# A change to a kernel

A Trainium2 kernel in Tile. Each change is traced through the code before it is run; then its result is given, and at the end why.

## The inputs

From the reference program:

~~~python
kernel_name = 'mk_perceiver_d4_seqx_r4_4fa2cb'
~~~

The reference program's inputs, by name, type and shape:

~~~text
x: float32 [2, 256, 256]
ctx_1024: float32 [2, 4096, 256]
mask_BxS2_ik0: int32 [2, 4096]
L0_xattn_q_w: float32 [256, 256]
L0_xattn_q_b: float32 [256]
L0_xattn_k_w: float32 [256, 256]
L0_xattn_k_b: float32 [256]
L0_xattn_v_w: float32 [256, 256]
L0_xattn_v_b: float32 [256]
L0_attn_w_down_q: float32 [128, 256]
L0_attn_w_down_kv: float32 [128, 256]
L0_attn_w_up_q: float32 [1024, 128]
L0_attn_w_up_k: float32 [1024, 128]
L0_attn_w_up_v: float32 [1024, 128]
L0_attn_w_out: float32 [256, 1024]
L0_attn_ln_scale: float32 [256]
L0_attn_ln_bias: float32 [256]
L0_ffn_w1: float32 [1024, 256]
L0_ffn_conv_w: float32 [1024, 1, 3]
L0_ffn_conv_b: float32 [1024]
L0_ffn_w2: float32 [256, 1024]
L1_xattn_Wq: float32 [256, 256]
L1_xattn_Wk: float32 [256, 256]
L1_xattn_Wv: float32 [256, 256]
L1_xattn_Wo: float32 [256, 256]
L1_attn_Wq: float32 [256, 256]
L1_attn_Wk: float32 [256, 256]
L1_attn_Wv: float32 [256, 256]
L1_attn_Wu: float32 [256, 256]
L1_attn_bu: float32 [256]
L1_ffn_gate_w: float32 [256, 16]
L1_ffn_gate_b: float32 [16]
L1_ffn_shared_wg: float32 [256, 128]
L1_ffn_shared_wu: float32 [256, 128]
L1_ffn_shared_wd: float32 [128, 256]
L1_ffn_experts_wg: float32 [16, 256, 128]
L1_ffn_experts_wu: float32 [16, 256, 128]
L1_ffn_experts_wd: float32 [16, 128, 256]
L2_attn_norm_w: float32 [256]
L2_attn_Wq: float32 [256, 1024]
L2_attn_Wkv: float32 [256, 2048]
L2_attn_Wout: float32 [1024, 256]
L2_attn_Wg: float32 [256, 16]
L2_ffn_W_r: float32 [256, 256]
L2_ffn_W_k: float32 [256, 256]
L2_ffn_W_v: float32 [256, 256]
L2_ffn_mu_r: float32 [256]
L2_ffn_mu_k: float32 [256]
L3_xattn_Wq: float32 [256, 256]
L3_xattn_Wk: float32 [256, 256]
L3_xattn_Wv: float32 [256, 256]
L3_xattn_Wp: float32 [256, 256]
L3_xattn_focusing_factor: float32 []
L3_attn_Wqkv: float32 [256, 768]
L3_attn_bqkv: float32 [768]
L3_attn_Wout: float32 [256, 256]
L3_attn_bout: float32 [256]
L3_ffn_wqkv: float32 [2, 256, 1536]
L3_ffn_q_scale: float32 [2, 64]
L3_ffn_k_scale: float32 [2, 64]
L3_ffn_wo: float32 [2, 512, 256]
L3_ffn_ln_g: float32 [2, 256]
L3_ffn_ln_b: float32 [2, 256]
L3_ffn_w1: float32 [2, 256, 1364]
L3_ffn_b1: float32 [2, 1364]
L3_ffn_w2: float32 [2, 682, 256]
L3_ffn_b2: float32 [2, 256]
~~~

## The kernel

This version passes the check below. Parts that the changes do not touch are left out, as marked.

~~~python
# ... lines 1 to 3 stand in the diff
import concourse.tile as tile
from concourse import mybir
from concourse.masks import make_identity
F32 = mybir.dt.float32
BF16 = mybir.dt.bfloat16
I32 = mybir.dt.int32
AF = mybir.ActivationFunctionType
ALU = mybir.AluOpType
AX = mybir.AxisListType
P = 128
NB = 2
S = 256
T = NB * S
NT = T // P
D = 256
ND = D // P
NK = 4096
KC = 512
NKC = NK // KC
H = 16
DH = D // H
HP = 32
NC16 = H * HP // P
NHALF = NC16 // 2
VH = DH + 1
VW = (H - 1) * VH + HP
NG = P // HP
HID = 682
# ... lines 32 to 37 stand in the diff
VECTORS = {
    "L0x_qb": (4,), "L0x_kb": (4,), "L0x_vb": (4,), "row16": (4,), "row17": (4,),
    "L0a_g": (2,), "L0a_b": (2,), "L0f_cw": (8, 3), "L0f_cb": (8,),
    "L1a_ob": (2,), "L1f_gb": (16,),
    "L2a_wg": (2, 16), "L2a_nw": (2,), "L2f_mur": (2,), "L2f_muk": (2,),
    "L3x_ff": (1,), "L3a_qb": (4,), "L3a_kb": (4,), "L3a_vb": (256,), "L3a_ob": (2,),
    **{
        f"L3f{i}_{n}": shape
        for i in range(2)
        for n, shape in (("b1", (2, 6)), ("b2", (2,)), ("lg", (2,)), ("lb", (2,)), ("scales", (4,)))
# ... lines 48 to 51 left out
class Net:
    def __init__(self, tc, ctx, ins, out):
        self.tc, self.nc, self.ins, self.out = tc, tc.nc, ins, out
        self.psum, self.temp, self.bufs = None, None, {}
# ... lines 56 to 59 left out
        self.small = pool("small", bufs=6)
        self.constants()
    @contextmanager
    def banks(self, mm=2, sc=2, acc=2):
        assert mm + 2 * sc + acc <= 8
        with self.tc.tile_pool(name="psum", space=bass.MemoryType.PSUM, reuse_waits="tile") as pool:
            before = self.psum, self.bufs
            self.psum, self.bufs = pool, dict(mm=mm, sc=sc, acc=acc)
            yield
            self.psum, self.bufs = before
    @contextmanager
    def stage(self):
        with self.banks(), self.tc.tile_pool(name="temp", bufs=2, reuse_waits="tile") as self.temp:
            yield
    def bank(self, tag, name):
        shape = [P, 2, 512] if tag == "sc" else [P, 512]
        return self.psum.tile(shape, F32, tag=tag, name=name, bufs=self.bufs[tag])
    def mm(self, name="mm"):
        return self.bank("mm", name)
    def sc(self, name="sc"):
        return self.bank("sc", name)
    def acc(self, name="acc"):
# ... lines 82 to 89 stand in the diff
    def load(self, *names):
        nc = self.nc
        t = self.weights.tile([P, 2048], F32, tag="w", name=f"w_{names[0]}")
        at, parts = 0, []
        for name in names:
            src = self.ins[name]
            n = int(np.prod(src.shape[1:]))
            letters = "abcde"[: len(src.shape) - 1]
            flat = src
            view = t[:, at : at + n]
            if len(letters) > 1:
                flat = src.rearrange(f"p {' '.join(letters)} -> p ({' '.join(letters)})")
                sizes = {c: s for c, s in zip(letters, src.shape[1:])}
# ... lines 103 to 124 left out
    def constants(self):
# ... lines 126 to 129 left out
        self.vectors = c([P, sum(int(np.prod(v)) for v in VECTORS.values())], "vectors")
# ... lines 131 to 134 left out
        self.ones = c([P, P], "ones")
        nc.gpsimd.memset(self.ones, 1.0)
        self.share = c([P, P], "share")
        nc.gpsimd.memset(self.share, 1.0 / D)
        self.eps5 = c([P, 1], "eps5")
        nc.gpsimd.memset(self.eps5, 1e-5)
# ... lines 141 to 146 stand in the diff
        part = self.small.tile(shape, BF16, tag=f"part{x.shape[1:]}", name="part", bufs=2)
        rest = self.small.tile(shape, F32, tag=f"rest{x.shape[1:]}", name="rest", bufs=2)
        for i in range(2):
            of = rest if i else x
            nc.vector.tensor_copy(part, of)
            nc.vector.tensor_copy(outs[:, i, ..., :n], part)
            nc.vector.tensor_tensor(rest, of, part, ALU.subtract)
        nc.vector.tensor_copy(outs[:, 2, ..., :n], rest)
    def inverses(self, a, ps=None):
        ps = self.mm("sums") if ps is None else ps
        for qt in range(2):
            self.matmuls(ps[:, qt * NG : (qt + 1) * NG], [(a[:, qt * P : (qt + 1) * P], self.den)])
        r = self.small.tile([P, 2, NG], F32, tag="inverses", name="inverses", bufs=2)
        self.nc.vector.reciprocal(r, ps[:, : 2 * NG].rearrange("p (q g) -> p q g", g=NG))
        return r
    def to_heads(self, r, ps=None):
        ps = self.mm("den") if ps is None else ps
        for qt in range(2):
# ... lines 165 to 173 left out
    def copy(self, out, in_):
        self.nc.any.tensor_copy(out, in_)
# ... lines 176 to 208 left out
        ps = self.acc("rstd_ps")
# ... lines 210 to 238 left out
    def project(self, w, chunks, m):
        ps = self.mm("proj")
        self.matmuls(ps, [(w[:, d, m * P : (m + 1) * P], c) for d, c in enumerate(chunks)])
        return ps
    def add_projection(self, x, w, chunks, bias=None, more=(), pool=None):
# ... lines 244 to 256 left out
    def self_attention(self, work, qT, kT, v_of, oT, mask=None, causal=False, gates=None, before=None, negated=None):
        nc = self.nc
        HR = P // 2
        items = [(c, b, qt) for c in range(qT.shape[1]) for b in range(NB) for qt in range(2)]
        state, pTs, os = {}, {}, {}
        def scores(n):
            c, b, qt = items[n]
            nk = (qt + 1) * P if causal else S
            q0 = b * S + qt * P
            sc = self.sc("scores")
            for j in range(2):
                rows = slice(j * HR, (j + 1) * HR)
                nc.tensor.matmul(
                    sc[:, j, :nk],
                    lhsT=qT[rows, c, q0 : q0 + P],
                    rhs=kT[rows, c, b * S : b * S + nk],
                    start=True,
                    stop=True,
                )
            top = self.sm(2, name="top")
            p = work.tile([P, 2, S], F32, tag="p", name="p", bufs=5)
            if mask is None:
                nc.vector.tensor_reduce(top, sc[:, :, :nk], AX.X, ALU.max, negate=True)
            else:
                for j in range(2):
                    nc.vector.tensor_tensor_reduce(
                        p[:, j, :nk],
                        sc[:, j, :nk],
                        mask[:, qt, :nk],
                        -1.0 if negated is None else negated(b * 2 + qt, c * 2 + j),
                        -NEG,
                        ALU.add,
                        ALU.min,
                        top[:, j : j + 1],
                    )
            r = self.sm(2, name="r")
            for j in range(2):
                nc.scalar.activation(
                    p[:, j, :nk],
                    sc[:, j, :nk] if mask is None else p[:, j, :nk],
                    AF.Exp,
                    bias=top[:, j : j + 1],
                    scale=1.0 if mask is None else -1.0,
                    accum_out=r[:, j : j + 1],
                )
            state[n] = p, r
# ... lines 303 to 311 left out
        def transpose(n):
            c, b, qt = items[n]
            p, _ = state.pop(n)
# ... lines 315 to 321 left out
            to = pTs[c, b][:, :, :nkt, qt * P : (qt + 1) * P]
# ... lines 323 to 326 left out
        def weigh(n):
            c, b, _ = items[n]
            o, pT = self.acc("o"), pTs.pop((c, b))
            for j in range(2):
                for kt in range(2):
                    q0 = kt * P if causal else 0
                    nc.tensor.matmul(
                        o[j * HR : (j + 1) * HR, q0:S],
                        lhsT=v_of(b * 2 + kt, c * 2 + j),
                        rhs=pT[:, j, kt, q0:],
                        start=kt == 0,
                        stop=kt == 1,
                    )
            nc.vector.tensor_copy(oT[:, c, b * S : (b + 1) * S], o[:, :S])
# ... lines 341 to 355 left out
    def context_attention(self, x, q_bias, k_bias, v_bias, wq, wk, values, layer, alive=None, block=None):
        tc = self.tc
        by_program = {mybir.EngineType.PE, mybir.EngineType.DVE, mybir.EngineType.Activation}
        with tc.tile_pool(name="xa", bufs=1, reuse_waits="tile") as big, tc.tile_pool(name="xa_ctx", bufs=2, reuse_waits="tile") as cpool:
            a = ContextAttention(self, layer, big, cpool, (wk, k_bias), v_bias)
            if layer == 0:
                self.nc.sync.dma_start(out=self.vectors, in_=self.ins["vectors"])
                self.context_constants()
                self.focus = Focus(self)
            a.wv, wo = values()
            if block is not None:
                with tc.manual_schedule(engines={mybir.EngineType.PE}), self.stage():
                    x = block(x, a.begin(3))
            with tc.manual_schedule(engines=by_program):
                return self.attend_to_context(a, x, q_bias, wq, wo, alive)
    def attend_to_context(self, a, x, q_bias, wq, wo, alive):
        tc = self.tc
        with self.stage():
            norm = self.center(self.halves(x))
            if not a.begun:
                a.beginning = a.begin(2)
# ... lines 377 to 383 stand in the diff
        ):
            a.attend(vpool, ppool, fpool)
        with self.stage():
            return a.give_back(x, wo)
    def context_constants(self):
        nc, const = self.nc, self.const
        c = lambda shape, name, dtype=F32: const.tile(shape, dtype, name=name, tag=name)
        NR = NB * NKC
        self.den = c([P, NG], "den")
        nc.vector.tensor_copy(self.den, self.ident.rearrange("p (g r) -> p g r", r=HP)[:, :, DH])
        self.key_masks = self.tc.dram_tile([2, NR, KC], F32, name="key_masks")
        with self.tc.tile_pool(name="mask", bufs=1, reuse_waits="tile") as tmp:
            mi = tmp.tile([NR, KC], I32, name="mask_i", tag="mask_i")
# ... lines 397 to 405 left out
    def find_alive(self):
# ... lines 407 to 409 left out
        for b in range(NB):
            for sign, base in ((1, -b * NKC), (-1, b * NKC + NKC - 1)):
                nc.gpsimd.affine_select(
# ... lines 413 to 416 left out
                    fill=0.0,
# ... lines 418 to 421 left out
        ps = self.mm("alive_ps")
# ... lines 423 to 435 left out
    def quantize_tokens(self, work, out, src, rows):
        nc = self.nc
        scale, inverse = self.sm(rows, name="scale"), self.sm(rows, name="inverse")
        nc.vector.tensor_reduce(scale, src, AX.X, ALU.max, apply_absolute_value=True)
# ... lines 440 to 444 left out
        for r in range(rows):
            of = scale[:, r : r + 1], inverse[:, r : r + 1]
            to = None if out is None else out[:, r, :]
            more.append(self.quantize(work, to, src[:, r, :], *of, -128.0, 127.0, nc.vector))
        return more
    def quantize_weights(self, work, w, total, n, engine):
        nc = self.nc
        ps = self.mm("w_mean")
# ... lines 453 to 457 left out
        for at in range(0, 2048, 1024):
            part = w[:, at : at + 1024]
# ... lines 460 to 470 left out
    def from_tokens(self, outs, src, n, more=None):
        for m in range(0, n, 4):
            k = min(4, n - m)
            ps = self.mm("feat_ps")
            for i in range(k):
                at, to = slice((m + i) * P, (m + i + 1) * P), ps[:, i * P : (i + 1) * P]
# ... lines 477 to 481 left out
def run(steps, n=None):
    for _ in steps if n is None else zip(range(n), steps):
        pass
class Focus:
    def __init__(self, net):
        self.net, self.nc = net, net.nc
        const, nc = net.const, net.nc
        src = net.ins["L3x_wk"]
        self.wk = const.tile(list(src.shape), F32, name="f_wk", tag="f_wk")
# ... lines 491 to 498 left out
        self.kc = [const.tile([P, ND, D + 1], F32, name=f"kc{b}", tag=f"kc{b}") for b in range(NB)]
    def magnitudes(self, pool, y, total, t, ps, scales=(1.0, -0.01)):
# ... lines 501 to 505 left out
    def weigh(self, y, total, factor):
        nc = self.nc
        top, norm = (self.net.sm(NT, name=n, tag=n) for n in ("f_top", "f_norm"))
        nc.scalar.activation(y, y, AF.Ln, bias=self.eps)
        ready = self.net.sm(1, name="ready", tag="ready")
        nc.scalar.activation(ready, self.eps, AF.Exp)
        nc.gpsimd.tensor_scalar(y, y, self.power[:, 0:1], 1.0, ALU.mult, ALU.mult)
        yield
        nc.vector.tensor_reduce(top, y, AX.X, ALU.max, negate=True)
        yield
        for t in range(NT):
            nc.scalar.activation(
                y[:, t, :], y[:, t, :], AF.Exp, bias=top[:, t : t + 1], accum_out=norm[:, t : t + 1]
            )
            if t % 2:
                yield
        nc.vector.tensor_tensor(factor, total[:, 0, :], total[:, 1, :], ALU.add)
        nc.vector.tensor_scalar(factor, factor, 1.0 / D, 1e-6, ALU.mult, ALU.add)
        nc.vector.reciprocal(norm, norm)
        nc.vector.tensor_tensor(factor, factor, norm, ALU.mult)
# ... lines 526 to 553 left out
        nc, net = self.nc, self.net
# ... lines 555 to 577 left out
    def start(self, b, pool):
        self.b, self.pool, self.chunks, self.ctx, self.weighing, self.taken = b, pool, [], [], [], []
        self.loads = iter([(kc, i) for kc in range(NKC) for i in range(2)])
        self.tokens = pool.tile([P, NT, D + 1], F32, name="f_tok", tag="f_tok", bufs=1)
# ... lines 582 to 584 left out
    def load(self):
        KH = KC // 2
        kc, i = next(self.loads, (None, None))
        if kc is None:
            return
        ctx = self.pool.tile([P, ND, KH], F32, name="f_ctx", tag="f_ctx", bufs=2)
# ... lines 591 to 593 left out
        kc = next(self.token_loads, None)
# ... lines 595 to 597 left out
    def project(self, kc, first, n=1):
        net, nc = self.net, self.nc
        if first == 0:
            y = self.pool.tile([P, NT, D], F32, name="fy", tag="fy", bufs=3)
            total = net.sm(2, NT, name="f_total", tag="f_total")
            factor = net.sm(NT, name="f_factor", tag="f_factor")
            self.chunks.append((y, total, factor))
            self.weighing.append(self.weigh(y, total, factor))
            if kc == 0:
                self.load_tokens()
        ps = net.mm("f_ps")
        y, total, factor = self.chunks[kc]
        for i in range(n):
            t = first + i
            if t % 2 == 0:
# ... lines 613 to 638 stand in the diff
    PER = 16
    LAG = 2
    KEY_TILES = 14
    VALUE_TILES = 11
    def __init__(self, net, layer, big, cpool, keys, v_bias):
        self.net, self.nc, self.layer, self.cpool = net, net.nc, layer, cpool
        (self.wk, self.k_bias), self.v_bias = keys, v_bias
        tile = lambda shape, name: big.tile(shape, F32, name=f"xa_{name}", tag=name)
        self.queries = tile([P, NB, NC16, S], "q")
# ... lines 648 to 656 left out
        self.mx, self.weights, self.values, self.value_ctx, self.key_ctx = {}, {}, {}, {}, []
        self.key_loads = iter([(b, kc) for b, _ in self.UNITS for kc in range(0, NKC, 2)])
        self.value_loads = iter([(b, kc, k2) for b in range(NB) for kc in range(NKC) for k2 in range(2)])
        self.load_keys_ctx()
    def fill_key_tiles(self, first, last):
        for t in self.key_tiles[first:last]:
            self.nc.scalar.copy(t, self.net.ones[:, 0:1].to_broadcast([P, KC]))
    def begin(self, n):
        self.begun = n
        if self.layer > 0:
# ... lines 667 to 673 stand in the diff
        by_batch = lambda ap: ap.rearrange("p (b s) -> p b s", b=NB)
        self.q_bias, self.alive = q_bias, alive
        pair = net.sc("q_ps")
        chunks = net.mm("q_ps"), net.mm("q_ps"), pair[:, 0], pair[:, 1]
        def project(c, copied=True):
            net.matmuls(chunks[c], [(wq[:, d, c * P : (c + 1) * P], of) for d, of in enumerate(norm.chunks)])
            if copied:
                nc.scalar.copy(self.queries[:, :, c], by_batch(chunks[c]))
        project(0, copied=False)
        net.measure(norm)
        project(1)
        project(2)
        ps = net.widen(norm.rstd)
# ... lines 687 to 691 left out
    def add_bias(self, engine, b, c):
        of, bias = self.queries[:, b, c], self.q_bias[:, c : c + 1]
# ... lines 694 to 702 left out
    def give_back(self, x, wo):
        new = self.net.new_x()
        for m in range(ND):
            ps = self.net.mm("proj")
            for b in range(NB):
                self.net.matmuls(
                    ps[:, b * S : (b + 1) * S],
                    [(wo[:, c, m * P : (m + 1) * P], self.q[b * NC16 + c]) for c in range(NC16)],
                )
# ... lines 712 to 757 stand in the diff
                self.weighings.setdefault(g + behind, []).append(kc)
            logs.add(g + 1)
# ... lines 760 to 808 stand in the diff
                at += 1
# ... lines 810 to 816 stand in the diff
        focus = net.focus
        self.vpool, self.ppool = vpool, ppool
        for _ in range(4):
            self.load_values_ctx()
        focus.start(self.layer, fpool)
        fills = self.plan()
        n = len(self.UNITS)
# ... lines 824 to 854 stand in the diff
        b, kc = next(self.key_loads, (None, None))
        if b is None:
            return
        pair = []
        for i in range(2):
            ctx = self.cpool.tile([P, ND, KC], F32, name=f"ctx_k{i}", tag=f"ctx_k{i}", bufs=1)
# ... lines 861 to 888 stand in the diff
            mask = net.key_masks[self.layer, b * NKC + kc + i]
            nc.sync.dma_start(out=rows[:, DH + 1], in_=mask.unsqueeze(0).to_broadcast([NG, KC]))
            for g in range(NG):
                at = i * HR + g * DH
                nc.sync.dma_start(out=k[g * HP : g * HP + DH, :], in_=dense[at : at + DH, :])
    def load_values_ctx(self):
        b, kc, k2 = next(self.value_loads, (None, None, None))
        if b is None:
            return
        KH = KC // 2
# ... lines 899 to 926 stand in the diff
        nc.vector.tensor_tensor(out, self.weighed, self.net.to_heads(self.inverses), ALU.mult)
# ... lines 928 to 939 stand in the diff
            rows = slice(i * HP, (i + 1) * HP)
            nc.tensor.matmul(
                banks[i],
                lhsT=self.q[u][rows, qt * P : (qt + 1) * P],
                rhs=k[rows, :],
# ... lines 945 to 956 stand in the diff
        k = self.key_tiles[(u * NKC + kc) % self.KEY_TILES]
        banks, parts = self.net.four("s2")
        for kk in range(2):
            at = slice((2 * k2 + kk) * P, (2 * k2 + kk + 1) * P)
            for i in range(NG):
                rows = slice(i * HP, (i + 1) * HP)
                nc.tensor.matmul(
                    banks[i][:, kk * S : (kk + 1) * S],
                    lhsT=k[rows, at],
                    rhs=self.q[u][rows, :],
                    start=True,
                    stop=True,
                )
        self.weights[u, n] = p = self.ppool.tile([P, NG, 2 * S], F32, name="p", tag="p", bufs=2)
        for i, sc in parts:
            nc.scalar.activation(p[:, i : i + sc.shape[1], :], sc, AF.Exp, scale=DH**-0.5)
    def weigh(self, u, n):
# ... lines 974 to 995 stand in the diff
    return net.context_attention(x, qb, kb, vb, wq, wk, lambda: net.load("L0x_wv", "L0x_wo"), 0)
def l0_attn(net, x):
    nc, tc = net.nc, net.tc
    wdq, wdkv, wuv = net.load("L0a_wdq", "L0a_wdkv", "L0a_wuv")
    wuq, wuqs = net.load("L0a_wuq", "L0a_wuqs")
# ... lines 1001 to 1004 left out
    net.measure(norm, again=net.eps5)
    NCH = 8
    with tc.tile_pool(name="l0a", bufs=1, reuse_waits="tile") as big, tc.tile_pool(name="l0a_w", bufs=2, reuse_waits="tile") as work:
        cos, sin = net.vec("rope_cos", big), net.vec("rope_sin", big)
        lat, downs = [], (wdq, wdkv)
        bias = net.acc("beta_ps")
# ... lines 1011 to 1016 left out
        for i, ps in enumerate(made):
# ... lines 1018 to 1045 left out
        net.quantized = [net.load("L0f_w1"), net.load("L0f_w2")]
        totals = []
        def add_up(c):
            if c >= NCH - 2:
                totals.append(big.tile([P, 1], F32, name=f"w_abs{c}", tag=f"w_abs{c}"))
                w = net.quantized[c - NCH + 2].rearrange("p a b -> p (a b)")
                nc.vector.tensor_reduce(totals[-1], w, AX.X, ALU.add, apply_absolute_value=True)
# ... lines 1053 to 1062 left out
def l0_ffn(net, x, between):
# ... lines 1064 to 1067 left out
    with tc.tile_pool(name="l0f", bufs=1, reuse_waits="tile") as big, tc.tile_pool(name="l0f_w", bufs=2, reuse_waits="tile") as work:
# ... lines 1069 to 1119 left out
def l0_ffn_and_l1_xattn(net, x):
    wq, wk = net.load("L1x_wq", "L1x_wk")
    wv, wo = net.load("L1x_wv", "L1x_wo")
# ... lines 1123 to 1126 left out
def small_attention(net, x, wq, wk, wv, wo, scale, qb=None, kb=None, vb=None, ob=None, window=None):
    by_program = {mybir.EngineType.PE, mybir.EngineType.DVE, mybir.EngineType.Activation}
    with net.tc.manual_schedule(engines=by_program):
        with net.tc.tile_pool(name="sa", bufs=1, reuse_waits="tile") as big, net.tc.tile_pool(name="sa_w", bufs=1, reuse_waits="tile") as work:
            a = SmallAttention(net, big, work, scale, vb, window)
            with net.banks(mm=1, sc=3, acc=1), net.tc.tile_pool(name="temp", bufs=2, reuse_waits="tile") as net.temp:
# ... lines 1133 to 1135 left out
class SmallAttention:
    UNITS = [(b, c) for b in range(NB) for c in range(NC16)]
    def __init__(self, net, big, work, scale, v_bias, window):
        self.net, self.nc, self.work, self.scale, self.v_bias = net, net.nc, work, scale, v_bias
# ... lines 1140 to 1150 left out
        self.weights, self.weighed = {}, {}
    def project(self, norm, wq, wk, wv, q_bias, k_bias):
        net, nc, hc = self.net, self.nc, norm.chunks
# ... lines 1154 to 1162 left out
        heads = self.v[:, :, : H * VH].rearrange("p t (h e) -> p t h e", e=VH)[:, :, :, :DH]
# ... lines 1164 to 1214 left out
        pairs = [self.net.sc(name) for _ in range(2)]
# ... lines 1216 to 1237 left out
    def first_scores(self, u):
        tops = self.tops[u % 2].rearrange("p q (h e) -> p h q e", e=HP)
        for i, sc in enumerate(self.both("s1", self.q[u], self.keys(u))):
            self.nc.vector.tensor_reduce(
                tops[:, 2 * i : 2 * i + 2, :, DH],
                sc.rearrange("p h (q k) -> p h q k", q=2),
                AX.X,
                ALU.max,
                negate=True,
            )
    def shift_queries(self, u, ps):
        for qt in range(2):
            self.nc.tensor.transpose(ps[:, qt * P : (qt + 1) * P], self.tops[u % 2][:, qt, :], self.net.ident)
        self.nc.vector.tensor_tensor(self.q[u], self.q[u], ps[:, :S], ALU.add)
    def scores(self, u):
        self.weights[u] = []
        for sc in self.both("s2", self.keys(u), self.q[u]):
            p = self.work.tile([P, 2, 2 * S], F32, name="p", tag="p", bufs=6)
            self.nc.scalar.activation(p, sc, AF.Exp, scale=self.scale)
            self.weights[u].append(p)
    def weigh(self, u):
        nc = self.nc
        b, c = self.UNITS[u]
        self.acc = acc = self.net.acc("attn_acc")
        ps = self.weights.pop(u)
        for kt in range(2):
            for i in range(NG):
                at = (c * NG + i) * VH
                nc.tensor.matmul(
                    acc[i * HP : (i + 1) * HP, :S],
                    lhsT=self.v[:, b * 2 + kt, at : at + HP],
                    rhs=ps[i // 2][:, i % 2, kt * S : (kt + 1) * S],
                    start=kt == 0,
                    stop=kt == 1,
                )
        self.weighed[u] = self.work.tile([P, S], F32, name="a", tag="a", bufs=3)
        nc.scalar.copy(self.weighed[u], acc[:, :S])
    def normalize(self, u, ps):
        nc, a = self.nc, self.weighed.pop(u)
        b, c = self.UNITS[u]
        den = self.net.to_heads(self.inverses, ps)
        nc.vector.tensor_tensor(self.oT[:, c, b * S : (b + 1) * S], a, den, ALU.mult)
def l1_attn(net, x):
    wq, wk = net.load("L1a_wq", "L1a_wk")
    wv, wo = net.load("L1a_wv", "L1a_wo")
    ob, kb = net.vec("L1a_ob"), net.vec("row16")
    return small_attention(net, x, wq, wk, wv, wo, 1.0 / 16.0, kb=kb, ob=ob)
def l1_ffn(net, x):
# ... lines 1286 to 1291 left out
    with (
        tc.manual_schedule(engines={mybir.EngineType.PE, mybir.EngineType.DVE}),
        tc.tile_pool(name="l1f", bufs=1, reuse_waits="tile") as big,
        tc.tile_pool(name="l1f_w", bufs=2, reuse_waits="tile") as work,
# ... lines 1296 to 1299 left out
        parts = big.tile([P, NT, R3], F32, name="parts", tag="parts")
# ... lines 1301 to 1308 left out
        ps = net.mm("gate_ps")
# ... lines 1310 to 1325 left out
        sc = next(shared)
# ... lines 1327 to 1333 left out
        first = work.tile([P, T], F32, tag="shared", name="shared", bufs=1)
# ... lines 1335 to 1337 left out
        weights, made, taken = {}, {}, {-1: first}
# ... lines 1339 to 1388 left out
        ps = net.mm("wT_ps")
# ... lines 1390 to 1413 left out
def l2_xattn(net, x):
    nc, tc = net.nc, net.tc
    KT = NK // P
    new = net.new_x()
    with (
        tc.manual_schedule(engines={mybir.EngineType.PE}),
        tc.tile_pool(name="l2x", bufs=1, reuse_waits="tile") as big,
        tc.tile_pool(name="l2x_t", bufs=5, reuse_waits="tile") as cpool,
        tc.tile_pool(name="l2x_n", bufs=4, reuse_waits="tile") as npool,
    ):
# ... lines 1424 to 1427 left out
        def weights(b):
# ... lines 1429 to 1453 left out
            N = 1024
# ... lines 1455 to 1483 left out
        pairs = [(b, k) for b in range(NB) for k in range(0, KT, 2)]
# ... lines 1485 to 1515 left out
def l2_attn(net, x):
    nc, tc, const = net.nc, net.tc, net.const
    wq, wk = net.load("L2a_wq"), net.load("L2a_wk")
    wv, wout = net.load("L2a_wv"), net.load("L2a_wout")
# ... lines 1520 to 1524 left out
    net.measure(norm, again=eps)
    hc = norm.chunks
    NCH = 8
    with tc.tile_pool(name="l2a", bufs=1, reuse_waits="tile") as big, tc.tile_pool(name="l2a_w", bufs=2, reuse_waits="tile") as work:
# ... lines 1529 to 1538 left out
        ps = net.mm("gate_ps")
# ... lines 1540 to 1570 left out
def l2_ffn(net, x):
    nc, tc = net.nc, net.tc
    wr, wk, wv = net.load("L2f_wr", "L2f_wk", "L2f_wv")
# ... lines 1574 to 1580 left out
    with tc.tile_pool(name="l2f", bufs=1, reuse_waits="tile") as big:
# ... lines 1582 to 1585 left out
                t = big.tile([P, T], F32, name="part", tag="part", bufs=2)
# ... lines 1587 to 1605 left out
    nc, tc, focus = net.nc, net.tc, net.focus
    wq, wv, wp = net.load("L3x_wq", "L3x_wv", "L3x_wp")
# ... lines 1608 to 1621 left out
        weigh = {}
# ... lines 1623 to 1641 left out
        kept = big.tile([P, NT, D], F32, name="kept", tag="kept")
# ... lines 1643 to 1667 left out
    full = pool.tile([P, 2, S], F32, name=f"{name}_f", tag=f"{name}_f")
    nc.gpsimd.memset(full, 0.0)
    for qt in range(2):
# ... lines 1671 to 1687 left out
    wq, wk = net.load("L3a_wq", "L3a_wk")
    wv, wo = net.load("L3a_wv", "L3a_wo")
# ... lines 1690 to 1761 left out
            bias = big.tile([P, 2, 2], F32, name="bias", tag="bias")
# ... lines 1763 to 1858 left out
        net = Net(tc, ctx, ins, out)
# ... lines 1860 to 1913 left out
    ctx = i["ctx_1024"]
# ... lines 1915 to 1960 left out
    wq, wk, wv = np.split(i["L3_attn_Wqkv"], 3, -1)
# ... lines 1962 to 1999 left out
~~~

## The check

Each version is built for the chip and then run in the instruction-level simulator with its race detector on. The run must end, and the outputs must be finite and agree with the reference within bounds. A version can fail by a data race, a semaphore race, a deadlock, NaN or inf, wrong values, a read of memory that it has not written, or a refusal by the build. The simulator fills memory that was never written with NaN and refuses most reads of bytes that still belong to an earlier tile. Tile gives a tile its slot at its first write; tiles of one tag take their slots in the order in which the code first writes them, while other ready work may be reordered; a deadlock over slots is found when the kernel is built. The race detector takes semaphore waits and drains, with what follows from them, as order. Queue order serves between TensorE's matmuls and transposes, except in the row-tile case below; on another engine it does not order a compute instruction's write after an earlier compute instruction's read, whatever the distance. It also counts as data races, when nothing orders them, two engines on one PSUM bank and 32-partition quadrant, reads included; two matmuls from different row tiles of one tiling mode into one bank and quadrant; and two Pool instructions in which different Q7 cores both read or both write the same 16 partitions, the cores being counted from each operand's start partition. A wait on an engine's compute instruction covers its earlier compute instructions. Most reads of SBUF or PSUM bytes last written under another tensor's name are refused, padding included.

## Change 1, to the kernel above

~~~diff
--- before.py
+++ after.py
@@ -1,3 +1,4 @@
+from functools import partial
 from contextlib import ExitStack, contextmanager, nullcontext
 import numpy as np
 import concourse.bass as bass
@@ -32,6 +33,7 @@
 NHC = -(-HID // P)
 NEG = -1e30
 KEY_OFF = -1e9
+LOWEST = -3.0e38
 MAGIC = 12582912.0
 R3 = 3 * HP
 KEEP = 11
@@ -82,8 +84,7 @@
         return self.bank("acc", name)
     def four(self, name):
         ones, pair = [self.mm(name) for _ in range(2)], self.sc(name)
-        banks = [*ones, pair[:, 0], pair[:, 1]]
-        return banks, [(0, ones[0].unsqueeze(1)), (1, ones[1].unsqueeze(1)), (2, pair)]
+        return [*ones, pair[:, 0], pair[:, 1]], [(0, ones[0].unsqueeze(1)), (1, ones[1].unsqueeze(1)), (2, pair)]
     def sm(self, *shape, dtype=F32, tag=None, name="sm"):
         n = int(np.prod(shape))
         return self.small.tile([P, *shape], dtype, tag=tag or f"sm{n}", name=name)
@@ -141,6 +142,11 @@
     def matmuls(self, out, pairs):
         for i, (lhsT, rhs) in enumerate(pairs):
             self.nc.tensor.matmul(out, lhsT=lhsT, rhs=rhs, start=i == 0, stop=i == len(pairs) - 1)
+    def by_columns(self, out, pairs):
+        for i, (lhsT, rhs) in enumerate(pairs):
+            for g in range(NG):
+                cols = slice(g * HP, (g + 1) * HP)
+                self.nc.tensor.matmul(out[cols], lhsT=lhsT[:, cols], rhs=rhs, start=i == 0, stop=i == len(pairs) - 1)
     def in_three(self, outs, x, n):
         nc = self.nc
         shape = list(x.shape)
@@ -377,7 +383,7 @@
                 run(a.beginning, 1)
             a.take_queries(norm, wq, q_bias, alive)
         with (
-            self.banks(mm=3, sc=2, acc=1),
+            self.banks(mm=4, sc=2, acc=0),
             tc.tile_pool(name="xa_v", bufs=1, reuse_waits="tile") as vpool,
             tc.tile_pool(name="xa_p", bufs=1, reuse_waits="tile") as ppool,
             tc.tile_pool(name="focus", bufs=2, reuse_waits="tile") as fpool,
@@ -613,26 +619,25 @@
                 self.load()
             ctx = self.ctx[kc * 2 + t // 2]
             at = slice(t % 2 * P, (t % 2 + 1) * P)
-            net.matmuls(ps[:, i * D : (i + 1) * D], [(ctx[:, d, at], self.wk[:, d, :]) for d in range(ND)])
+            net.by_columns(ps[:, i * D : (i + 1) * D], [(ctx[:, d, at], self.wk[:, d, :]) for d in range(ND)])
         nc.scalar.copy(y[:, first : first + n, :], ps[:, : n * D].rearrange("p (t d) -> p t d", t=n))
         self.taken += [(y, total, first + i) for i in range(n)]
-        yield
     def magnitudes_of_taken(self):
         for y, total, t in self.taken:
             self.magnitudes(self.pool, y, total, t, y[:, t, :])
         self.taken = []
-    def add_up(self, kc, m):
+    def add_up(self, kc, m, first, n=1):
         nc = self.nc
         k, _, _ = self.chunks[kc]
-        ps = self.net.mm("kc_sum")[:, : D + 1]
-        self.net.matmuls(ps, [(k[:, t, m * P : (m + 1) * P], self.tokens[:, t, :]) for t in range(NT)])
-        yield
-        kc_sum = self.kc[self.b][:, m, :]
+        cols = slice(first * P, (first + n) * P + first + n - 1)
+        ps = self.net.mm("kc_sum")[:, : cols.stop - cols.start]
+        self.net.by_columns(ps, [(k[:, t, m * P : (m + 1) * P], self.tokens[:, t, cols]) for t in range(NT)])
+        kc_sum = self.kc[self.b][:, m, cols]
         if kc == 0:
             nc.vector.tensor_copy(kc_sum, ps)
         else:
             nc.vector.tensor_tensor(kc_sum, kc_sum, ps, ALU.add)
-        if m == ND - 1:
+        if m == ND - 1 and first + n == 2:
             self.load_tokens()
 class ContextAttention:
     UNITS = [(b, c) for b in range(NB) for c in range(NC16)]
@@ -667,7 +672,7 @@
             self.fill_key_tiles(0, self.KEY_TILES)
             yield
         for j in range(n):
-            run(self.project_keys(j))
+            self.project_keys(j, 0, 2)
             yield
     def take_queries(self, norm, wq, q_bias, alive):
         net, nc = self.net, self.nc
@@ -712,46 +717,54 @@
             self.nc.vector.tensor_tensor(new[:, m, :], x[:, m, :], ps, ALU.add)
         return new
     def plan(self):
+        for ease in range(40):
+            fills = self.plan_with(0.05 * ease)
+            if fills is not None:
+                return fills
+    def plan_with(self, ease):
         PER, LAG, n = self.PER, self.LAG, len(self.UNITS)
         STEPS = (n + 1) * PER + LAG + 2
         focus = self.net.focus
-        fills, todo, kinds, last = {}, [], {}, n * PER
+        fills, todo, last = {}, [], n * PER
         self.done = {}
-        short, full = 2.0, 2.75
         taken = [0.0] * (STEPS + 8)
+        small = [0.0] * (STEPS + 8)
         for u in range(n):
             at = PER * (u + 1)
-            fills[at] = self.shift_queries(u)
+            fills[at] = [partial(self.shift_queries, u)]
             taken[at - 1] += 0.3
             taken[at] += 0.43
+            small[at] = 0.5
             at = PER * (u + 2) + LAG + 1
             self.done[at] = u
-            taken[at - 1] += 0.43
             taken[at] += 0.25
+            small[at] = 0.8
             if u < n - 1:
-                fills[at + 1] = self.normalize(u)
+                fills[at + 1] = [partial(self.normalize, u)]
                 taken[at + 1] += 0.43 if self.v_bias is None else 0.8
+                small[at + 1] = 0.7
+        make = dict(keys=self.project_keys, values=self.project_values, features=focus.project, sums=focus.add_up)
+        add = lambda deadline, earliest, kind, *which: todo.append([deadline, earliest, kind, which, 0])
         for kc in range(NKC):
             first = 5 + 31 * kc // 2
-            todo += [(first + 2 * t + 4, first + t, ("features", kc, t)) for t in range(NT)]
-            todo += [(first + 29.5 + m, first + 14, ("sums", kc, m)) for m in range(ND)]
+            for t in range(0, NT, 2):
+                add(first + 2 * t + 6, first + t, "features", kc, t)
+            for m in range(ND):
+                add(first + 29.5 + m, first + 14, "sums", kc, m)
         for j in range(self.begun, n * NKC // 2):
             i = 2 * j + 1 - self.KEY_TILES
-            free = max(4 * j - 8, 2 * i + PER + LAG + 1 if i >= 0 else 0)
-            todo.append((4 * j - (5 if j < NKC // 2 else 3), free + 1, ("keys", j)))
+            free = max(4 * j - 9, 2 * i + PER + LAG + 1 if i >= 0 else 0)
+            add(4 * j - (5 if j < NKC // 2 else 4), free + 1, "keys", j)
         for b in range(NB):
             for kc in range(NKC):
                 for k2 in range(2):
                     i = b * NKC + kc - self.VALUE_TILES
                     free = (i // NKC + 1) * NC16 * PER + LAG + 2 * (i % NKC) + 2 if i >= 0 else -1
-                    first = (b * NC16 + 1) * PER + LAG + 2 * kc + k2
-                    todo.append((first, free + 1, ("values", b, kc, k2)))
-        todo.sort()
-        fixed = sorted(fills)
-        make = dict(keys=self.project_keys, values=self.project_values, features=focus.project, sums=focus.add_up)
+                    add((b * NC16 + 1) * PER + LAG + 2 * kc + k2 - 1, free + 1, "values", b, kc, k2)
+        todo.sort(key=lambda t: t[:2])
         self.weighings, self.rankings, costs = {}, {}, focus.costs()
-        begin, over, logs, credit = {}, {}, set(), 0.0
-        ranked, at, waiting = 0, 0, []
+        begin, over, logs, credit, due = {}, {}, set(), 0.0, 0.0
+        ranked, at, waiting, keyed = 0, 0, [], -9
         def take_logs(g):
             kc, _ = waiting.pop(0)
             for behind in (0, 2, 3, 4, 5):
@@ -760,49 +773,57 @@
             taken[g + 2] += 1.22
             taken[g + 5] += 0.65
             begin[kc] = g + 6
-        def ready(g, deadline, earliest, which):
-            kind, kc, *_ = which
-            if earliest > g or (g in logs and kind != "sums" and deadline > g):
+        def ready(g, deadline, earliest, kind, which, part):
+            if earliest > g or (g in logs and kind != "sums" and deadline > g + 1):
                 return False
             if kind == "keys":
-                return kinds.get(g - 1) != kind or deadline <= g
+                return part > 0 or keyed < g - 2 or deadline <= g + 1
+            kc = which[0]
             if kind == "features":
-                return kc < 3 or not any(w[:2] == ("sums", kc - 3) for _, _, w in todo)
+                return kc < 3 or not any(w[2] == "sums" and w[3][0] == kc - 3 for w in todo)
             return kind != "sums" or over.get(kc, g) + 1 < g
-        def pressed(g):
-            for n, (deadline, _, _) in enumerate(todo):
-                if n + 1 + sum(g < f <= deadline for f in fixed) > deadline - g:
-                    return True
-            return False
+        def rate(g):
+            most, parts = 0.0, 0
+            for deadline, _, _, _, part in todo:
+                parts += 2 - part
+                room = int(deadline) - g + 1 - sum(small[g : int(deadline) + 1])
+                most = max(most, parts / max(room, 0.5))
+            return most
         for g in range(STEPS):
-            room = short
-            t = None if g in fills else next((t for t in todo if ready(g, *t)), None)
-            if t is not None:
-                todo.remove(t)
-                kind, *which = t[2]
-                kinds[g] = kind
-                assert t[0] >= g or kind in ("features", "sums"), (g, t)
-                fills[g] = make[kind](*which)
+            due = min(due + rate(g), 3.0) if g >= PER else 2.0
+            k = int(due + 0.5 - small[g])
+            due -= small[g]
+            done = 0
+            while done < k:
+                t = next((t for t in todo if ready(g, *t)), None)
+                if t is None:
+                    break
+                deadline, _, kind, which, part = t
+                assert deadline + 0.5 >= g or kind in ("features", "sums"), (g, t)
+                parts = min(2 - part, k - done)
                 if kind == "features":
-                    kc, tile = which
-                    if tile + 1 < NT and pressed(g):
-                        todo.remove(next(t for t in todo if t[2] == ("features", kc, tile + 1)))
-                        fills[g] = focus.project(kc, tile, 2)
-                        room, tile = full, tile + 1
-                    if tile == NT - 1:
-                        waiting.append((kc, g))
+                    which, part0 = (which[0], which[1] + part), ()
                 else:
-                    room = full
-                    taken[g] += 0.42 * (kind == "sums")
-                    if kind == "sums" and waiting and waiting[0][1] < g - 1:
-                        take_logs(g - 1)
+                    part0 = (part,)
+                fills.setdefault(g, []).append(partial(make[kind], *which, *part0, parts))
+                done += parts
+                t[4] += parts
+                if t[4] == 2:
+                    todo.remove(t)
+                if kind == "keys":
+                    keyed = g
+                if kind == "sums":
+                    taken[g] += 0.13 + 0.14 * parts
+                if kind == "features" and t[4] == 2 and t[3][1] == 2:
+                    waiting.append((t[3][0], g))
+            due -= done
             if g < PER:
-                room = 0.5
-            if g >= last + 1:
-                room = 2.2
+                room, due = 0.7, 0.0
+            else:
+                room = 0.25 + 0.857 * done + small[g] + (1.2 if g > last else 0.0)
             if waiting and waiting[0][1] < g and (ranked == waiting[0][0] or ranked + 1 == waiting[0][0] and at >= 30):
                 take_logs(g)
-            credit = min(credit, 0.5) + room - taken[g]
+            credit = min(credit, 0.5) + room + ease - taken[g]
             while ranked < NKC and begin.get(ranked, STEPS) <= g and credit > 0.3:
                 self.rankings.setdefault(g, []).append(ranked)
                 credit -= costs[at]
@@ -810,7 +831,8 @@
                 if at == len(costs):
                     over[ranked] = g
                     ranked, at = ranked + 1, 0
-        assert not todo and ranked == NKC, (todo, ranked)
+        if todo or ranked < NKC:
+            return None
         return fills
     def attend(self, vpool, ppool, fpool):
         net, nc, PER, LAG = self.net, self.nc, self.PER, self.LAG
@@ -824,31 +846,34 @@
         ready = net.sm(1, name="ready", tag="ready")
         nc.scalar.activation(ready, net.eps5, AF.Exp)
         rankings = {}
+        self.kept, self.to_keep = ppool.tile([P, 2, KC], F32, name="kept", tag="kept"), None
         for g in range((n + 1) * PER + LAG + 2):
             second = g - PER - LAG
+            if 0 <= second < n * PER:
+                self.scores(second // PER, second % PER)
             if g < n * PER:
                 self.first_scores(g // PER, g % PER)
+            self.keep()
             run(self.beginning)
             if 1 <= g < n:
                 self.finish_queries(g)
             if self.layer == 0:
                 for t in self.key_tiles[4:][3 * g : 3 * g + 3]:
                     nc.gpsimd.memset(t, 1.0)
-            run(fills.get(g, ()))
+            if 0 <= second - 1 < n * PER:
+                self.weigh((second - 1) // PER, (second - 1) % PER)
+            for fill in fills.get(g, ()):
+                fill()
             for kc in self.rankings.get(g, ()):
                 if kc not in rankings:
                     y, _, factor = focus.chunks[kc]
                     rankings[kc] = focus.sparsify(fpool, y, factor)
                 run(rankings[kc], 1)
-            if 0 <= second < n * PER:
-                self.scores(second // PER, second % PER)
             focus.magnitudes_of_taken()
-            if 0 <= second - 1 < n * PER:
-                self.weigh((second - 1) // PER, (second - 1) % PER)
             if g in self.done:
                 self.inverses = net.inverses(self.weighed)
                 if self.done[g] == n - 1:
-                    run(self.normalize(n - 1))
+                    self.normalize(n - 1)
             for kc in self.weighings.get(g, ()):
                 run(focus.weighing[kc], 1)
     def load_keys_ctx(self):
@@ -861,28 +886,32 @@
             self.nc.sync.dma_start(out=ctx, in_=self.net.ins["ctxT"][b, kc + i])
             pair.append(ctx)
         self.key_ctx.append(pair)
-    def project_keys(self, j):
+    def project_keys(self, j, first, n=1):
         net, nc = self.net, self.nc
         (b, c), kc = self.UNITS[j // (NKC // 2)], j % (NKC // 2) * 2
         HR = P // 2
-        dense = self.cpool.tile([P, KC], F32, name="k_dense", tag="k_dense")
-        ps = net.mm("k_ps")
+        if first == 0:
+            self.dense = self.cpool.tile([P, KC], F32, name="k_dense", tag="k_dense")
+        dense, at = self.dense, slice(first * S, (first + n) * S)
+        ps = net.mm("k_ps")[:, : n * S]
         for d in range(ND):
             for i, ctx in enumerate(self.key_ctx[j]):
-                nc.tensor.matmul(
-                    ps[i * HR : (i + 1) * HR, :],
-                    lhsT=self.wk[:, d, c * HR : (c + 1) * HR],
-                    rhs=ctx[:, d, :],
-                    start=d == 0,
-                    stop=d == ND - 1,
-                )
-            if d < ND - 1:
-                yield
+                for row in (i * HR, i * HR + HP):
+                    col = c * HR + row % HR
+                    nc.tensor.matmul(
+                        ps[row : row + HP, :],
+                        lhsT=self.wk[:, d, col : col + HP],
+                        rhs=ctx[:, d, at],
+                        start=d == 0,
+                        stop=d == ND - 1,
+                    )
+        if self.k_bias is None:
+            nc.scalar.copy(dense[:, at], ps)
+        else:
+            nc.scalar.activation(dense[:, at], ps, AF.Identity, bias=self.k_bias[:, c : c + 1])
+        if first + n < 2:
+            return
         self.load_keys_ctx()
-        if self.k_bias is None:
-            nc.scalar.copy(dense, ps)
-        else:
-            nc.scalar.activation(dense, ps, AF.Identity, bias=self.k_bias[:, c : c + 1])
         for i in range(2):
             k = self.key_tiles[(2 * j + i) % self.KEY_TILES]
             rows = k.rearrange("(g r) n -> g r n", r=HP)
@@ -899,28 +928,27 @@
         ctx = self.cpool.tile([P, ND, KH], F32, name="ctx_v", tag="ctx_v", bufs=4)
         self.nc.sync.dma_start(out=ctx, in_=self.net.ins["ctxT"][b, kc, :, :, k2 * KH : (k2 + 1) * KH])
         self.value_ctx[b, kc, k2] = ctx
-    def project_values(self, b, kc, k2):
+    def project_values(self, b, kc, k2, first, n=1):
         net, nc = self.net, self.nc
-        if k2 == 0:
+        if k2 == first == 0:
             v = self.vpool.tile([P, KC // P, VW], F32, name="xv", tag="xv", bufs=self.VALUE_TILES)
             nc.gpsimd.memset(v, 1.0)
             self.values[b, kc] = v
         v, ctx = self.values[b, kc], self.value_ctx[b, kc, k2]
         ps = net.mm("v_ps")
-        for kk in range(2):
-            at = slice(kk * P, (kk + 1) * P)
-            net.matmuls(ps[:, kk * D : (kk + 1) * D], [(ctx[:, d, at], self.wv[:, d, :]) for d in range(ND)])
-            if kk == 0:
-                yield
-        heads = v[:, 2 * k2 : 2 * k2 + 2, : H * VH].rearrange("p k (h e) -> p k h e", e=VH)
-        nc.scalar.copy(heads[:, :, :, :DH], ps.rearrange("p (k h e) -> p k h e", k=2, e=DH))
-        self.load_values_ctx()
+        for i in range(n):
+            at = slice((first + i) * P, (first + i + 1) * P)
+            net.by_columns(ps[:, i * D : (i + 1) * D], [(ctx[:, d, at], self.wv[:, d, :]) for d in range(ND)])
+        at = 2 * k2 + first
+        heads = v[:, at : at + n, : H * VH].rearrange("p k (h e) -> p k h e", e=VH)
+        nc.scalar.copy(heads[:, :, :, :DH], ps[:, : n * D].rearrange("p (k h e) -> p k h e", k=n, e=DH))
+        if first + n == 2:
+            self.load_values_ctx()
     def shift_queries(self, u):
         nc = self.nc
         ps = self.net.mm("top_ps")
         for qt in range(2):
             nc.tensor.transpose(ps[:, qt * P : (qt + 1) * P], self.tops[qt], self.net.ident)
-        yield
         nc.vector.tensor_tensor(self.q[u], self.q[u], ps[:, :S], ALU.add)
     def normalize(self, u):
         nc, out = self.nc, self.q[u]
@@ -928,12 +956,12 @@
         if self.v_bias is not None:
             c = self.UNITS[u][1]
             nc.vector.tensor_scalar_add(out, out, self.v_bias[:, c : c + 1])
-        yield
     def first_scores(self, u, n):
         nc = self.nc
         kc, qt = n // 2, n % 2
         if n == 0:
             self.mx[u] = self.net.small.tile([P, 2, NG, NKC], F32, tag="mx", name="mx", bufs=2)
+            nc.gpsimd.memset(self.mx[u], LOWEST)
         k, mx = self.key_tiles[(u * NKC + kc) % self.KEY_TILES], self.mx[u]
         banks, parts = self.net.four("s1")
         for i in range(NG):
@@ -945,12 +973,24 @@
                 start=True,
                 stop=True,
             )
-        for i, sc in parts:
-            nc.vector.tensor_reduce(mx[:, qt, i : i + sc.shape[1], kc], sc, AX.X, ALU.max)
+        kept = self.kept[:, qt]
+        for i in range(2):
+            to = mx[:, qt, i, kc : kc + 1]
+            if kc % 2 != i and (kc > 0 and kc < NKC):
+                nc.vector.tensor_tensor_reduce(kept, banks[i], kept, 1.0, LOWEST, ALU.max, ALU.max, to)
+            elif i == 1 and kc in (0, NKC - 1):
+                nc.vector.tensor_reduce(to, banks[i], AX.X, ALU.max)
+            else:
+                self.to_keep = kept, banks[i]
+        nc.vector.tensor_reduce(mx[:, qt, 2:, kc], parts[2][1], AX.X, ALU.max)
         if n == self.PER - 1:
             for qt in range(2):
                 top = self.tops[qt].rearrange("p (h e) -> p h e", e=HP)[:, :, DH]
                 nc.vector.tensor_reduce(top, mx[:, qt], AX.X, ALU.max, negate=True)
+    def keep(self):
+        if self.to_keep is not None:
+            self.nc.scalar.copy(*self.to_keep)
+        self.to_keep = None
     def scores(self, u, n):
         nc = self.nc
         kc, k2 = n // 2, n % 2
@@ -974,22 +1014,23 @@
         nc = self.nc
         kc, k2 = n // 2, n % 2
         b, c = self.UNITS[u]
-        if n == 0:
-            self.acc = self.net.acc("attn_acc")
+        acc = self.net.mm("attn_acc")[:, :S]
         ps, v = self.weights.pop((u, n)), self.values[b, kc]
         for kk in range(2):
             for i in range(NG):
                 at = (c * NG + i) * VH
                 nc.tensor.matmul(
-                    self.acc[i * HP : (i + 1) * HP, :S],
+                    acc[i * HP : (i + 1) * HP],
                     lhsT=v[:, 2 * k2 + kk, at : at + HP],
                     rhs=ps[:, i, kk * S : (kk + 1) * S],
-                    start=n == kk == 0,
-                    stop=n == self.PER - 1 and kk == 1,
+                    start=kk == 0,
+                    stop=kk == 1,
                 )
-        if n == self.PER - 1:
-            self.weighed = self.ppool.tile([P, S], F32, name="a", tag="a")
-            nc.vector.tensor_copy(self.weighed, self.acc[:, :S])
+        if n == 0:
+            self.weighed = self.ppool.tile([P, S], F32, name="a", tag="a", bufs=2)
+            nc.vector.tensor_copy(self.weighed, acc)
+        else:
+            nc.vector.tensor_tensor(self.weighed, self.weighed, acc, ALU.add)
 def l0_xattn(net, x):
     wk, wq = net.load("L0x_wk", "L0x_wq")
     qb, kb, vb = net.vec("L0x_qb"), net.vec("L0x_kb"), net.vec("L0x_vb")
~~~

### Trace

1. The hunks, in order.
- Import of `partial`; constant `LOWEST = -3.0e38`; `four` returns the same two lists.
- `by_columns`: each matmul is split into four 32-column pieces `out[cols]`.
- Banks for attention: `mm=3, sc=2, acc=1` becomes `mm=4, sc=2, acc=0`.
- Focus: `project` and `add_up` stop being generators; `add_up` gets `first, n` and a column slice of `tokens`, `ps`, `kc`.
- `begin` calls `project_keys(j, 0, 2)`.
- `plan` retries `plan_with(ease)`; tasks have two parts; fills are lists of partials.
- `attend`: new tile `kept` (4 KiB per partition); the order is now scores, first_scores, keep, weigh, fills, rankings, magnitudes, done.
- `project_keys`, `project_values`: halves, column tiles; `self.dense` is kept over parts.
- `shift_queries`, `normalize`: no yields.
- `first_scores`: Pool memset of `mx`, `tensor_tensor_reduce` against `kept`; new `keep`.
- `weigh`: a fresh `mm` bank each call, summed on the Vector engine into `self.weighed`, tag `a`, `bufs=2`.

2. Banks. `assert mm + 2 * sc + acc <= 8` gives 4 + 4 + 0 = 8. Does anything in this phase still ask for `acc`? The printed methods (`weigh`, `inverses`, `to_heads`, `project_keys`, `project_values`, `add_up`, `shift_queries`) use `mm`. Some Focus lines are left out. Each printed `mm` tile is consumed before the next operation that needs another, except that `four` holds two, and in `first_scores` one waits for `keep`, which follows at once. With four slots no cycle forms.

3. `by_columns`. The flags are `start=i == 0` per quadrant. For D = 256, the first output slice is columns 0:256 and finishes both d before slice 256:512 starts. By the Trainium skill's page on PSUM, `first_mm` clears bits over the bank and the written quadrants, not data; the first group is already complete, so nothing is lost. All pieces use K = 128, so there is one row tile and only column tiles differ. Closed.

4. `add_up` slices. first=0, n=1: 0:128. first=1, n=1: `slice(128, 256 + 1)` = 128:257. first=0, n=2: 0:257. Together they cover D + 1 = 257. `load_tokens` comes once, at m=1 with `first + n == 2`. m=0 has the smaller deadline and the same readiness, so it is finished first. Closed.

5. `project_keys`. Rows are 0, 32, 64, 96; `col = c * HR + row % HR` gives c*64 + 0, 32, 0, 32. Each quadrant takes d=0 with start and d=1 without, the same values as the two 64-row writes. Can another j take `self.dense` between parts? A part above 0 is always ready apart from `g in logs`, and then a later j, whose deadline is larger, is held too. Closed. Key tile deadline: the last part is asserted at g <= 4j - 4 (4j - 5 for early ones); the first reader is `first_scores` at g = 4j. Overwriting: the old reader i = 2j - 13 has its last `scores` at g = 2i + 19, and the earliest fill is one step later. Closed.

6. `project_values`. `k2 == first == 0` makes the tile once. Deadline for (b, kc, k2) with n = 2kc + k2 is 64b + 17 + n; the first `weigh` reads it at 64b + 19 + n. For the ring of 11, the last read of batch 0, tile kc is `weigh(3, 2kc+1)` at g = 48 + 2kc + 1 + 19 = 68 + 2kc, and `free + 1` = 69 + 2kc. Closed.

7. Maxima by pairs. For each qt:
- kc=0: i=0 is kept; i=1 is reduced at once.
- kc=1: i=0 is folded with kept (its kc 0) into `mx[..., 0, 1]`; i=1 is kept.
- kc=2: i=0 is set as `to_keep`; i=1 is folded with kept (its kc 1). `keep` runs after `first_scores`, so the fold reads the old bytes.
- kc=7: i=0 is folded with its kc 6; i=1 is reduced alone.
Every chunk is covered, and unfilled columns hold -3.0e38 from the memset, finite in fp32. `kept[:, qt]` is written in full at kc=0 before the read at kc=1. The fold has one PSUM input and one SBUF input, and its argument order matches the one in `self_attention`. Pool writes only SBUF. The Scalar copy and the Vector reads touch different banks. Closed.

8. The planner. Whether some `ease` of the 40 schedules everything cannot be worked by hand, since `costs()` is left out. The `assert` could fire, or `None` could be returned. Nothing printed shows that either happens; this remains a risk for a build failure.

9. `weigh` accumulation. At n=0: `self.weighed = self.ppool.tile(... bufs=2)` and a copy; at n=1 to 15 `tensor_tensor(self.weighed, self.weighed, acc, ALU.add)`. Sixteen parts are summed, each bank with `start=kk == 0`. The arithmetic for one unit is right. When is the name `self.weighed` rebound, and who reads it later?

10. Timing, with PER=16, LAG=2. `second = g - 18`, and `weigh` takes index g - 19. Unit 0: n=0 at g=19, n=15 at g=34. Unit 1, n=0: g=35. The readout of unit 0 is `at = PER * (u + 2) + LAG + 1` = 35, `self.done[35] = 0`. So g=35 holds both `weigh(1, 0)` and the readout of unit 0.

11. Order inside g=35: `self.weigh((second - 1) // PER, ...)` stands above `if g in self.done: self.inverses = net.inverses(self.weighed)`. Formerly `self.weighed` was set only at `n == self.PER - 1`, so at g=35 it was still unit 0's. Now `weigh(1, 0)` has rebound it, so `inverses` takes the denominators of unit 1's first 256 keys.

12. g=36: `weigh(1, 1)` adds the second part, then `fills[at + 1]` runs `normalize(0)`: `tensor_tensor(out, self.weighed, self.net.to_heads(self.inverses), ALU.mult)` with `out` = `self.q[0]`. The result is two sixteenths of unit 1's sum divided by the denominator of one sixteenth. Unit 0's total, in the other slot of tag `a`, is never read. Does a capture save it? `partial(self.normalize, u)` binds only u, and the attribute is looked up at the call. The suspicion stands.

13. Middle and last trips. u=3: `done` at 83 and `weigh(4, 0)` at 83: also wrong, and across batches. u=7: `done` at 147, index 128, which fails `< n * PER`; no `weigh`, so the last unit is right. Seven of eight units are wrong, in both layers that use this class.

14. Could this be another class of failure? The slot of unit 1 is fully written before it is read, and Tile orders the accesses by tile, so neither an unwritten read nor a race arises. The denominator is a sum of exponentials over 256 keys, relative to a global maximum; it is zero only if all those keys are masked or underflow. The mask lines are left out, so NaN is possible but is not shown. Values stay finite where no denominator is zero, and `give_back` projects `self.q[...]` into x.

15. Forecast. The certain fault, on every schedule the planner returns, is the rebinding of `self.weighed` one call before unit u is read, which puts the wrong attention output in seven of eight units. A planner failure at the build or a zero denominator ranks below it. Finite wrong values are expected.

Verdict before the run: it gives wrong values (chance of passing: 3 in 100).

### Result

The version was refused by the build.

~~~text
AssertionError: tensor_tensor_reduce: (op0=max, op1=max) has no custom-DVE op; supported combos are [('add', 'add'), ('add', 'max'), ('add', 'min'), ('mult', 'add'), ('mult', 'max'), ('subtract', 'max')]
  line 376, in context_attention: return self.attend_to_context(a, x, q_bias, wq, wo, alive)
  line 391, in attend_to_context: a.attend(vpool, ppool, fpool)
  line 855, in attend: self.first_scores(g // PER, g % PER)
  line 980, in first_scores: nc.vector.tensor_tensor_reduce(kept, banks[i], kept, 1.0, LOWEST, ALU.max, ALU.max, to)
~~~

## Trying a fix

The message says that `tensor_tensor_reduce` has no op for (max, max). The change's fold in `first_scores` passes `ALU.max, ALU.max`; `self_attention` uses the listed (add, min), so only the argument order was shared. At g=0 and 1, kc=0 folds nothing; g=2 is n=2, kc=1, whose i=0 is the first fold. A repair that keeps the pairing through `kept` must give the elementwise maximum and then its row maximum; no listed pair computes that, so `tensor_tensor` and `tensor_reduce` replace the call. Steps 9 to 13 hold too: at g=35 `weigh(1, 0)` rebinds `self.weighed` before unit 0 is read, so the sums are kept by unit until `normalize` pops them. The two slots of tag `a` suffice: unit 0 is popped at g=36, unit 2 starts at g=51.

~~~diff
--- before.py
+++ after.py
@@ -848,4 +848,5 @@
         rankings = {}
         self.kept, self.to_keep = ppool.tile([P, 2, KC], F32, name="kept", tag="kept"), None
+        self.weighed = {}
         for g in range((n + 1) * PER + LAG + 2):
             second = g - PER - LAG
@@ -872,5 +873,5 @@
             focus.magnitudes_of_taken()
             if g in self.done:
-                self.inverses = net.inverses(self.weighed)
+                self.inverses = net.inverses(self.weighed[self.done[g]])
                 if self.done[g] == n - 1:
                     self.normalize(n - 1)
@@ -953,5 +954,5 @@
     def normalize(self, u):
         nc, out = self.nc, self.q[u]
-        nc.vector.tensor_tensor(out, self.weighed, self.net.to_heads(self.inverses), ALU.mult)
+        nc.vector.tensor_tensor(out, self.weighed.pop(u), self.net.to_heads(self.inverses), ALU.mult)
         if self.v_bias is not None:
             c = self.UNITS[u][1]
@@ -978,5 +979,6 @@
             to = mx[:, qt, i, kc : kc + 1]
             if kc % 2 != i and (kc > 0 and kc < NKC):
-                nc.vector.tensor_tensor_reduce(kept, banks[i], kept, 1.0, LOWEST, ALU.max, ALU.max, to)
+                nc.vector.tensor_tensor(kept, banks[i], kept, ALU.max)
+                nc.vector.tensor_reduce(to, kept, AX.X, ALU.max)
             elif i == 1 and kc in (0, NKC - 1):
                 nc.vector.tensor_reduce(to, banks[i], AX.X, ALU.max)
@@ -1028,8 +1030,8 @@
                 )
         if n == 0:
-            self.weighed = self.ppool.tile([P, S], F32, name="a", tag="a", bufs=2)
-            nc.vector.tensor_copy(self.weighed, acc)
+            self.weighed[u] = self.ppool.tile([P, S], F32, name="a", tag="a", bufs=2)
+            nc.vector.tensor_copy(self.weighed[u], acc)
         else:
-            nc.vector.tensor_tensor(self.weighed, self.weighed, acc, ALU.add)
+            nc.vector.tensor_tensor(self.weighed[u], self.weighed[u], acc, ALU.add)
 def l0_xattn(net, x):
     wk, wq = net.load("L0x_wk", "L0x_wq")
~~~

The two plain instructions use forms printed elsewhere, one PSUM input and one SBUF input, and `keep` overwrites `kept` only after both. Each readout now names its unit. The fold was reached at g=2, after two `fills.get` calls, so the planner returned a plan there. The build stopped early, so the second layer's plan, the space for `kept` and the extra `a` slot, and slot deadlocks remain untested. Passing is more likely than not. Chance of passing: 72 in 100.

The patched version passed the check.

The pass confirms that the patched version builds and gives right values, with planning and space sufficient; it was not run on a chip. The patch cures the fault and keeps the pairing, but gives up the fused fold. The unit-keyed sums were not tested alone; summing under another name and assigning `self.weighed` only at the unit's last part should also do by the order of the calls. The forecast's "one PSUM input and one SBUF input" fits only `tensor_tensor`: `tensor_reduce(to, kept, AX.X, ALU.max)` reads SBUF alone, and no other printed `tensor_tensor` passes `ALU.max`.

## Why change 1 failed

A fused call of `tensor_tensor_reduce` builds only with a pair of operations that the builder supports, a rule that the message supplies. Before the change these lines used a plain `tensor_reduce` for each part that `four` returns, which needs no such pair.

The second fault has its own rule: an attribute read after the next unit starts must still name the old unit's tile. The last-part assignment protected it before.

On a chip. The build refuses this version, so no program exists and nothing reaches a chip.

The trace in hindsight. Step 7 went wrong. It closed the fold with "its argument order matches the one in `self_attention`". That compared positions and memories, but assumed that any two ALU operations were legal. No printed call vouched for the new pair.

Step 8 kept a planner failure open. The first run had already settled it for that call: `attend` had passed `fills = self.plan()`, and the fold is first reached after `fills.get(g, ())` had run at g=0 and g=1, which `None` would not have allowed. The pass settles it for the other layer too.

Steps 9 to 13 describe a real second fault by the order of the calls. No run showed it, since the build stopped before any value and the patched version mended both faults at once. Step 15 ranked it first and expected finite wrong values, but the build refused the version before any value.

To carry over. When a change calls `tensor_tensor_reduce` with a new pair of operations, check that pair against those the builder supports. A passing call with another pair vouches only for its argument order.
